# A change to a kernel

A Trainium2 kernel in raw Bass. Each change is traced through the code before it is run; then its result is given, and at the end why.

## The inputs

The reference program's inputs, by name, type and shape:

~~~text
x: float32 [6250, 256]
src: int32 [100000]
dst: int32 [100000]
edge_attr_16: float32 [100000, 16]
edge_attr_4: float32 [100000, 4]
L0_gnn_W_n: float32 [256, 256]
L0_gnn_attn_l: float32 [8, 32, 4]
L0_gnn_attn_r: float32 [8, 32, 4]
L0_gnn_attn_m: float32 [8, 16, 4]
L1_gnn_pW0: float32 [256, 256]
L1_gnn_pb0: float32 [256]
L1_gnn_lW0: float32 [256, 256]
L1_gnn_lb0: float32 [256]
L1_gnn_rW0: float32 [256, 256]
L1_gnn_pW1: float32 [256, 256]
L1_gnn_pb1: float32 [256]
L1_gnn_lW1: float32 [256, 256]
L1_gnn_lb1: float32 [256]
L1_gnn_rW1: float32 [256, 256]
L1_gnn_pW2: float32 [256, 256]
L1_gnn_pb2: float32 [256]
L1_gnn_lW2: float32 [256, 256]
L1_gnn_lb2: float32 [256]
L1_gnn_rW2: float32 [256, 256]
L1_gnn_ln_w: float32 [256]
L1_gnn_ln_b: float32 [256]
~~~

## The kernel

This version passes the check below. Parts that the changes do not touch are left out, as marked.

~~~python
import numpy as np
import concourse.bass as bass
from concourse import mybir
from contextlib import ExitStack
from itertools import count
fp32 = mybir.dt.float32
int32 = mybir.dt.int32
ALU = mybir.AluOpType
ACT = mybir.ActivationFunctionType
AX = mybir.AxisListType
P = 128
N, E, D = 6250, 100000, 256
HEADS, HD, KINDS, FEATS = 8, 32, 4, 16
LAYERS = 3
BLOCKS = -(-N // P)
TILES = 7
CHUNK = TILES * P
CHUNKS = -(-E // CHUNK)
SLOTS = 4
ROUNDS = CHUNKS // SLOTS
assert CHUNKS == ROUNDS * SLOTS and ROUNDS % 2 == 0
TABLE = BLOCKS * P + P
# ... lines 23 to 26 left out
GROUP = 7
DELAY = 2
STARTS = [SUPER * q // GROUP for q in range(GROUP)]
GROUPS = BLOCKS // GROUP
assert BLOCKS == GROUP * GROUPS and CHUNKS == SUPER * SUPERS and SUPERS == GROUPS
HW = HD + 1
WIDE = HEADS * HW
ROW = WIDE + HEADS * KINDS
SUMC = WIDE + 1
# ... lines 36 to 44 left out
        self.sem, self.buffers = sem, buffers
    def done(self, n):
        return self.buffers + n + 1
    def free(self, n):
        return n + 1
def phase(nc, name, **sems):
    stack = ExitStack()
    made = Mem()
    made.of = {}
    name = f"{name}{next(PHASE_NUMBERS)}"
    for key, buffers in sems.items():
        sem = nc.alloc_semaphore(f"{name}_{key}")
        made.of[key] = sem if buffers is None else Count(sem, buffers)
        if buffers:
            nc.gpsimd.sem_inc(sem, buffers)
    handles = [c.sem if isinstance(c, Count) else c for c in made.of.values()]
    def clear():
        nc.clear_and_free_semaphores(handles)
        nc.all_engine_barrier()
    stack.callback(clear)
    nc.all_engine_barrier()
    return stack, stack.enter_context(nc.Block()), made.of
def hold(eng, sem, value):
    eng.wait_ge(sem, value)
    eng.nop(nofuse=True)
def group_rows(ap):
    return ap.rearrange("(g j p) d -> g p j d", p=P, j=GROUP)
def rounds(eng, body):
    with eng.Fori(0, ROUNDS - 1) as i:
# ... lines 74 to 77 left out
def setup(nc, m, a):
    stack, block, s = phase(nc, "setup", zeroed=0, iota=0, loaded=None, tr_w=0, wt_done=0, fold=0, done_v=0, dv=0, conv=0,
                            zrows=0, zstored=None, flag=0, flag_far=0, fstored=None,
                            odd=0, odd_sum=0, odd_max=0)
    with stack:
        @block.gpsimd
# ... lines 84 to 90 left out
        @block.sync
        def _(sp):
            def load(out, in_):
                sp.dma_start(out, in_).then_inc(s["loaded"], 16)
            load(m.w_node[:, :, 0:D], a["L0_gnn_W_n"].rearrange("(k p) n -> p k n", p=P))
            sp.wait_ge(s["zeroed"].sem, 1)
            for t in range(TILES):
                load(m.attn_edge[t * FEATS:(t + 1) * FEATS, t, :].rearrange("f (h n) -> f h n", n=KINDS),
                     a["L0_gnn_attn_m"].rearrange("h f t -> f h t"))
            for l in range(LAYERS):
                for half, w in ((0, f"L1_gnn_pW{l}"), (1, f"L1_gnn_rW{l}")):
                    load(m.w_pr[:, l, :, half * D:(half + 1) * D], a[w].rearrange("(k p) n -> p k n", p=P))
                for half, w in ((0, f"L1_gnn_pb{l}"), (1, f"L1_gnn_lb{l}")):
                    load(m.bias[:, l, half * D:(half + 1) * D], a[w][None, :].to_broadcast([P, D]))
                load(m.w_l[:, l], a[f"L1_gnn_lW{l}"].rearrange("(k p) n -> p k n", p=P))
# ... lines 106 to 121 stand in the diff
                act.dma_start(out, in_).then_inc(s["loaded"], 16)
            load(m.src[:], a["src"])
# ... lines 124 to 132 stand in the diff
                for h in range(HEADS):
                    at = (h % 4) * HD
                    col = side * HEADS * KINDS + h * KINDS
                    load(m.attn_diag[at:at + HD, h // 4, col:col + KINDS], a[w][h])
# ... lines 137 to 142 stand in the diff
            nc.vector.memset(m.eps_ln[:], LN_EPS)
            nc.vector.memset(m.ones[:], 1.0)
            nc.vector.memset(m.flags, -FAR)
            nc.vector.memset(m.run_max, 0.0)
            nc.vector.memset(m.carry[:], 0.0)
            nc.vector.memset(m.sums_out, 0.0).then_inc(s["dv"].sem, 1)
            dve.wait_ge(s["iota"].sem, 1)
            nc.vector.tensor_scalar(m.ident[:], m.step[:], 0.0, None, ALU.is_equal).then_inc(s["dv"].sem, 1)
            dve.wait_ge(s["loaded"], loads)
            nc.vector.tensor_copy(m.first_f, m.first_all).then_inc(s["conv"].sem, 1)
            dve.wait_ge(s["conv"].sem, 1)
            nc.vector.tensor_scalar(m.window_p[:], m.first_f, m.iota_p[:, 0:1], None, ALU.add)
            nc.vector.memset(m.shift_by[:], 0.0).then_inc(s["conv"].sem, 1)
            dve.wait_ge(s["conv"].sem, 2)
            nc.vector.tensor_tensor(m.shift_by[:, 1:CHUNKS], m.first_f[:, 1:CHUNKS], m.first_f[:, 0:CHUNKS - 1], ALU.subtract)
            nc.vector.tensor_tensor(m.dst_rel[:].rearrange("p (c t) -> p c t", t=TILES),
                                    m.dst.rearrange("p (c t) -> p c t", t=TILES),
                                    m.first_f[:, :, None].to_broadcast([P, CHUNKS, TILES]), ALU.subtract)
# ... lines 161 to 166 stand in the diff
            dve.wait_ge(s["odd"].sem, 1)
            nc.vector.tensor_tensor(m.odd_span, m.last_all, m.odd_span, ALU.is_ge).then_inc(s["odd"].sem, 1)
            dve.wait_ge(s["odd"].sem, 2)
            nc.vector.tensor_reduce(m.odd[:], m.odd_all, AX.X, ALU.add).then_inc(s["odd"].sem, 1)
            dve.wait_ge(s["tr_w"].sem, 1)
            for j in range(2):
                last = nc.vector.tensor_copy(m.w_nodeT[:, j, :], m.ps[:, j, 0:D])
            last.then_inc(s["wt_done"].sem, 1)
            dve.wait_ge(s["fold"].sem, 1)
            nc.vector.tensor_copy(m.w_node[:, :, D:D + 2 * HEADS * KINDS],
                                  m.ps[:, 2:4, 0:2 * HEADS * KINDS]).then_inc(s["done_v"].sem, 1)
            dve.wait_ge(s["odd_sum"].sem, 1)
            nc.vector.tensor_copy(m.irregular[:], m.ps[0:1, 4, 0:1]).then_inc(s["done_v"].sem, 1)
            dve.wait_ge(s["done_v"].sem, 2)
        @block.tensor
        def _(pe):
# ... lines 183 to 185 left out
            pe.wait_ge(s["dv"].sem, 2)
            for k in range(2):
                for j in range(2):
                    last = nc.tensor.transpose(m.ps[:, j, k * P:(k + 1) * P],
                                               m.w_node[:, k, j * P:(j + 1) * P], m.ident[:])
            last.then_inc(s["tr_w"].sem, 1)
            pe.wait_ge(s["wt_done"].sem, 1)
            for k in range(2):
                for j in range(2):
# ... lines 195 to 220 stand in the diff
            at = j * 2 + k
            last = nc.tensor.transpose(m.ps[:, at // 4, (at % 4) * P:(at % 4 + 1) * P],
                                       rows[:, j, k * P:(k + 1) * P], m.ident[:])
    return last
def copy_transposed(nc, m):
    return nc.scalar.activation(m.hT.rearrange("p j k n -> p (j k n)"),
                                m.ps[:, 0:4, :].rearrange("p b n -> p (b n)")[:, 0:GROUP * D], ACT.Copy)
# ... lines 228 to 243 stand in the diff
                pool.wait_ge(s["evac"].sem, s["evac"].done((g + 1) * GROUP - 1))
                group_dma(pool, table, g, m.table_rows, store=True).then_inc(s["stored"], 16)
                group_dma(pool, right, g, m.right_rows, store=True).then_inc(s["stored"], 16)
                pool.wait_ge(s["stored"], 32 * (g + 1))
# ... lines 248 to 258 stand in the diff
                    out = m.ps[:, 4 + j % 4, :]
                    nc.vector.tensor_copy(m.table_rows[:, j, 0:WIDE].rearrange("p (h c) -> p h c", c=HW)[:, :, 0:HD],
# ... lines 261 to 281 stand in the diff
                    for k in range(2):
# ... lines 283 to 288 stand in the diff
        for half in range(2):
            for k in range(SLOTS):
                c = (r * 2 + half) * SLOTS + k
                hold(pool, s["rows_used"].sem, s["rows_used"].free(c))
                if k == 0:
                    nc.gpsimd.tensor_copy(m.index[:, half, :], m.src[:, bass.ds((r * 2 + half) * batch, batch)]).then_inc(s["index"].sem, 1)
                    hold(pool, s["index"].sem, s["index"].done(r * 2 + half))
                for t in range(TILES):
                    at = k * TILES + t
                    pool.indirect_dma_start(m.ring[:, k, t, 0:cols], None, table,
                                            bass.IndirectOffsetOnAxis(ap=m.index[:, half, at:at + 1], axis=0)).then_inc(s[f"rows{k}"], 16)
def window(eng, m, c):
    return eng.value_load(m.first[0:1, bass.ds(c, 1)], min_val=0, max_val=BLOCKS * P - 1)
def store_window(sp, m, s, c, slot, table, cols):
    first = window(sp, m, c)
    sp.wait_ge(s["kept"].sem, s["kept"].done(c))
    sp.dma_start(table[bass.ds(first, P), 0:cols], m.sums_out[:, slot, 0:cols]).then_inc(s["stored"], 16)
    hold(sp, s["stored"], 16 * c + 16)
    sp.sem_inc(s["store"].sem, 1)
def one_hot_of(nc, dve, m, s, c, k, wait):
    dve.wait_ge(s["summed"].sem, s["summed"].free(c))
    nc.vector.tensor_scalar(m.shift_mat[:, k % 2, :], m.step[:], m.shift_by[:, bass.ds(c, 1)], None, ALU.is_equal)
    nc.vector.tensor_tensor(m.one_hot[:, k % 2], m.iota_row[:, None, :].to_broadcast([P, TILES, P]),
                            m.dst_rel[:, bass.ds(c * TILES, TILES)][:, :, None].to_broadcast([P, TILES, P]),
                            ALU.is_equal).then_inc(s["onehot"].sem, 1)
def sum_tiles(nc, m, k, cols, tiles):
    for t in tiles:
        last = nc.tensor.matmul(m.ps[:, 6 + k % 2, 0:cols], m.one_hot[:, k % 2, t, :], m.ring[:, k, t, 0:cols],
                                start=(t == 0), stop=False)
    return last
NODE_SEMS = dict(htrans=1, ht=1, proj=1, evac=1, relu=0, put=None, put_free=1)
def there(n):
    return not isinstance(n, int) or 0 <= n < BLOCKS
def supersteps(eng, chunk, first, second):
    def superstep(g, left):
        for j in range(SUPER):
            chunk(g * (SUPER // SLOTS) + j // SLOTS, j % SLOTS, left + SUPER - 1 - j)
            for q, start in enumerate(STARTS):
                if j == start:
                    first(g * GROUP + q - DELAY)
                if j == start + 1:
                    second(g * GROUP + q - DELAY)
    superstep(0, SUPER)
    with eng.Fori(1, SUPERS - 1) as g:
        superstep(g, SUPER)
    superstep(SUPERS - 1, 0)
    for n in range(BLOCKS - DELAY, BLOCKS + 2):
        first(n)
        second(n)
def blocks_alone(eng, first, second):
    for n in range(-1, 2):
        first(n)
        second(n)
    with eng.Fori(2, BLOCKS - 1) as n:
        first(n)
        second(n)
    for n in range(BLOCKS - 1, BLOCKS + 2):
        first(n)
# ... lines 347 to 351 left out
def transpose_block(nc, m, bank, rows):
    for k in range(2):
        last = nc.tensor.transpose(m.ps[:, bank, k * P:(k + 1) * P], rows[:, k * P:(k + 1) * P], m.ident[:])
    return last
def project_transposed(nc, act, m, s, n):
    act.wait_ge(s["htrans"].sem, s["htrans"].done(n))
    act.wait_ge(s["proj"].sem, s["proj"].free(n))
    nc.scalar.activation(m.b_hT[:], m.ps[:, 4, 0:D], ACT.Copy).then_inc(s["ht"].sem, 1)
def project_relu(nc, act, m, s, n):
    act.wait_ge(s["evac"].sem, s["evac"].done(n))
    nc.scalar.activation(m.b_msg[:], m.b_msg[:], ACT.Relu).then_inc(s["relu"].sem, 1)
def project_transpose(nc, pe, m, s, n):
    pe.wait_ge(s["h"].sem, s["h"].done(n))
    pe.wait_ge(s["ht"].sem, s["ht"].free(n))
    transpose_block(nc, m, 4, m.b_h).then_inc(s["htrans"].sem, 1)
def project_multiply(nc, pe, m, s, l, n):
    pe.wait_ge(s["ht"].sem, s["ht"].done(n))
    pe.wait_ge(s["evac"].sem, s["evac"].free(n))
    for k in range(2):
        last = nc.tensor.matmul(m.ps[:, 5, :], m.b_hT[:, k * P:(k + 1) * P], m.w_pr[:, l, k, :], start=(k == 0), stop=(k == 1))
    last.then_inc(s["proj"].sem, 1)
def project_bias(nc, dve, m, s, l, n):
# ... lines 374 to 376 left out
    nc.vector.tensor_tensor(of_block(m.root, n), m.ps[:, 5, D:2 * D], m.bias[:, l, D:2 * D], ALU.add).then_inc(s["evac"].sem, 1)
def project_store(sp, m, s, table, n):
    sp.wait_ge(s["relu"].sem, s["relu"].done(n))
    sp.dma_start(block_rows(table, n), m.b_msg[:]).then_inc(s["put"], 16)
    hold(sp, s["put"], 16 * n + 16)
    sp.sem_inc(s["put_free"].sem, 1)
def norm_statistics(nc, dve, m, s, rows, n):
    nc.vector.bn_stats(m.b_bn[:], rows).then_inc(s["stats"].sem, 1)
    hold(dve, s["stats"].sem, s["stats"].done(n))
    nc.vector.bn_aggr(m.b_mv[:], m.b_bn[:]).then_inc(s["mv"].sem, 1)
def norm_scale(nc, dve, m, s, n):
    dve.wait_ge(s["std"].sem, s["std"].done(n))
    nc.vector.reciprocal(m.b_rstd[:], m.b_std[:]).then_inc(s["rstd"].sem, 1)
    dve.wait_ge(s["rstd"].sem, s["rstd"].done(n))
    nc.vector.scalar_tensor_tensor(m.b_shift[:], m.b_mv[:, 0:1], -1.0, m.b_rstd[:], ALU.mult, ALU.mult).then_inc(s["shift"].sem, 1)
def norm_sqrt(nc, act, m, s, n):
    act.wait_ge(s["mv"].sem, s["mv"].done(n))
    nc.scalar.activation(m.b_std[:], m.b_mv[:, 1:2], ACT.Sqrt, bias=m.eps_ln[:, 0:1]).then_inc(s["std"].sem, 1)
def norm_apply(nc, act, m, s, rows, func, n):
    act.wait_ge(s["shift"].sem, s["shift"].done(n))
    act.wait_ge(s["h_free"].sem, s["h_free"].free(n))
    nc.scalar.activation(m.b_h[:], rows, func, bias=m.b_shift[:, 0:1], scale=m.b_rstd[:, 0:1]).then_inc(s["h"].sem, 1)
NORM_SEMS = dict(stats=0, mv=0, std=0, rstd=0, shift=0)
class AttentionNodes:
    sems = dict(NODE_SEMS, **NORM_SEMS, sums=None, floors=0, recips=0, norm=1, x1=1, x1_put=None, x1_free=1, h=1)
    @staticmethod
    def sync(nc, sp, m, a, s):
        def first(n):
            pass
        def second(n):
            if there(n - 2):
                project_store(sp, m, s, m.tables[0], n - 2)
            if there(n):
                sp.wait_ge(s["x1"].sem, s["x1"].done(n))
                sp.dma_start(block_rows(m.x1, n), m.b_o[:]).then_inc(s["x1_put"], 16)
                hold(sp, s["x1_put"], 16 * n + 16)
                sp.sem_inc(s["x1_free"].sem, 1)
            if there(n + 1):
                sp.wait_ge(s["x1"].sem, s["x1"].free(n + 1))
                sp.dma_start(m.b_sums[:, 0:SUMC], block_rows(m.sums, n + 1)).then_inc(s["sums"], 16)
                sp.dma_start(m.b_x[:], block_rows(a["x"], n + 1)).then_inc(s["sums"], 16)
        return first, second
    @staticmethod
    def tensor(nc, pe, m, s):
        def first(n):
# ... lines 422 to 428 left out
    def vector(nc, dve, m, s):
        def first(n):
# ... lines 431 to 434 left out
            dve.wait_ge(s["sums"], 32 * n + 32)
# ... lines 436 to 440 left out
            nc.vector.reciprocal(m.b_weight[:], m.b_weight[:]).then_inc(s["recips"].sem, 1)
# ... lines 442 to 444 left out
            nc.vector.tensor_tensor(m.b_o[:].rearrange("p (h c) -> p h c", c=HD), heads[:, :, 0:HD],
                                    m.b_weight[:, :, None].to_broadcast([P, HEADS, HD]), ALU.mult).then_inc(s["norm"].sem, 1)
            dve.wait_ge(s["norm"].sem, s["norm"].done(n))
            nc.vector.tensor_tensor(m.b_o[:], m.b_o[:], m.b_x[:], ALU.add).then_inc(s["x1"].sem, 1)
            hold(dve, s["x1"].sem, s["x1"].done(n))
# ... lines 450 to 455 left out
    def scalar(nc, act, m, s):
        def first(n):
# ... lines 458 to 467 left out
class LayerNodes:
    def __init__(self, l):
        self.l, self.final = l, l == LAYERS - 1
        self.sems = dict(agg=None, atrans=1, at=1, lmm=1, o=1, norm2=0, root2=0, floor=0, recip=0, h=1)
        if self.final:
            self.sems.update(NORM_SEMS, x1=None, y=0, aff=0, affb=0, out=1, put=None, put_free=1)
        else:
            self.sems.update(NODE_SEMS, ey=0, e1=0, er=0)
    def sync(self, nc, sp, m, a, s):
        def first(n):
            if self.final:
# ... lines 479 to 483 left out
                if there(n):
                    sp.dma_start(m.b_x[:], block_rows(m.x1, n)).then_inc(s["x1"], 16)
        def second(n):
            if not self.final and there(n - 2):
                project_store(sp, m, s, m.tables[self.l + 1], n - 2)
            if there(n + 1):
                sp.wait_ge(s["atrans"].sem, s["atrans"].free(n + 1))
                sp.dma_start(m.b_sums[:, 0:D], block_rows(m.agg_dram, n + 1)).then_inc(s["agg"], 16)
        return first, second
    def tensor(self, nc, pe, m, s):
        def first(n):
# ... lines 495 to 500 left out
        def second(n):
            if there(n):
                pe.wait_ge(s["at"].sem, s["at"].done(n))
                pe.wait_ge(s["o"].sem, s["o"].free(n))
                for k in range(2):
                    last = nc.tensor.matmul(m.ps[:, 2, 0:D], m.b_aT[:, k * P:(k + 1) * P], m.w_l[:, self.l, k, :],
                                            start=(k == 0), stop=(k == 1))
                last.then_inc(s["lmm"].sem, 1)
# ... lines 509 to 511 left out
    def vector(self, nc, dve, m, s):
        def first(n):
            if not self.final and there(n - 2):
                project_bias(nc, dve, m, s, self.l + 1, n - 2)
        def second(n):
            if there(n):
                dve.wait_ge(s["lmm"].sem, s["lmm"].done(n))
                nc.vector.scalar_tensor_tensor(m.b_o[:], m.ps[:, 2, 0:D], m.inv_deg[:, bass.ds(n, 1)], of_block(m.root, n),
                                               ALU.mult, ALU.add).then_inc(s["o"].sem, 1)
# ... lines 521 to 523 left out
            nc.vector.tensor_scalar(m.b_norm[:], m.b_norm[:], NORM_EPS, -1.0, ALU.max, ALU.mult).then_inc(s["floor"].sem, 1)
            dve.wait_ge(s["floor"].sem, s["floor"].done(n))
            nc.vector.reciprocal(m.b_inv_norm[:], m.b_norm[:]).then_inc(s["recip"].sem, 1)
            if not self.final:
                dve.wait_ge(s["ey"].sem, s["ey"].done(n))
                nc.vector.tensor_scalar(m.b_ey[:], m.b_ey[:], 1.0, -1.0, ALU.add, ALU.mult).then_inc(s["e1"].sem, 1)
                dve.wait_ge(s["e1"].sem, s["e1"].done(n))
                nc.vector.reciprocal(m.b_ey[:], m.b_ey[:]).then_inc(s["er"].sem, 1)
                dve.wait_ge(s["er"].sem, s["er"].done(n))
                dve.wait_ge(s["htrans"].sem, s["htrans"].free(n))
                nc.vector.scalar_tensor_tensor(m.b_h[:], m.b_o[:], m.b_inv_norm[:, 0:1], m.b_ey[:], ALU.mult, ALU.mult).then_inc(s["h"].sem, 1)
            else:
                dve.wait_ge(s["recip"].sem, s["recip"].done(n))
                nc.vector.tensor_scalar(m.b_ey[:], m.b_o[:], m.b_inv_norm[:, 0:1], -1.0, ALU.mult, ALU.mult).then_inc(s["y"].sem, 1)
                hold(dve, s["y"].sem, s["y"].done(n))
# ... lines 539 to 541 left out
                nc.vector.tensor_tensor(m.b_h[:], m.b_h[:], m.ln_w[:], ALU.mult).then_inc(s["aff"].sem, 1)
# ... lines 543 to 545 left out
                dve.wait_ge(s["x1"], 16 * n + 16)
                nc.vector.tensor_tensor(m.b_h[:], m.b_h[:], m.b_x[:], ALU.add).then_inc(s["out"].sem, 1)
        return first, second
    def scalar(self, nc, act, m, s):
        def first(n):
# ... lines 551 to 558 left out
        def second(n):
            if there(n):
# ... lines 561 to 563 left out
                nc.scalar.activation(m.b_norm[:], m.b_norm2[:], ACT.Sqrt).then_inc(s["root2"].sem, 1)
                if not self.final:
                    act.wait_ge(s["recip"].sem, s["recip"].done(n))
                    nc.scalar.activation(m.b_ey[:], m.b_o[:], ACT.Exp, scale=m.b_inv_norm[:, 0:1]).then_inc(s["ey"].sem, 1)
# ... lines 568 to 571 left out
def nodes_alone(nc, m, a, name, nodes):
    stack, block, s = phase(nc, name, **nodes.sems)
# ... lines 574 to 586 left out
def layer(nc, m, a, l):
    nodes = LayerNodes(l)
    stack, block, s = phase(nc, f"layer{l}", rows0=None, rows1=None, rows2=None, rows3=None, index=0, rows_used=SLOTS,
                            onehot=0, summed=2, kept=2, stored=None, store=2, **nodes.sems)
# ... lines 591 to 627 left out
def attention(nc, m, a):
    nodes = AttentionNodes
    stack, block, s = phase(nc, "attend", rows0=None, rows1=None, rows2=None, rows3=None, index=0, rows_used=SLOTS,
                            edges0=None, edges1=None, edges2=None, edges3=None, oht=0, right=SLOTS, kinds=1, masked=0, red=0, leaky=SLOTS,
                            xt=1, fwd=2, bwd=SLOTS, mt=1, drop=1, diff=1, expd=0, fallen=2, weighed=0,
                            onehot=0, summed=2, scaled=2, kept=2, stored=None, store=2, **nodes.sems)
# ... lines 634 to 647 left out
    with stack:
# ... lines 649 to 652 left out
        def _(sp):
            def load(i, k):
                c = i * SLOTS + k
                first = window(sp, m, c)
                sp.wait_ge(s["right"].sem, s["right"].free(c))
                sp.wait_ge(s["leaky"].sem, s["leaky"].free(c))
                sp.wait_ge(s["bwd"].sem, s["bwd"].free(c))
                sem = s[f"edges{k}"]
                sp.dma_start(m.dst_bc[:, k, :], a["dst_edges"][bass.ds(c, 1)].to_broadcast([P, CHUNK])).then_inc(sem, 16)
                sp.dma_start(m.right[:, k, :], m.right_dram[bass.ds(first, P)]).then_inc(sem, 16)
                sp.dma_start(m.e_featT[:, k, :], featT[bass.ds(c, 1)].rearrange("o f e -> (o f) e")).then_inc(sem, 16)
                sp.dma_start(m.e_mask[:, k, :], mask[bass.ds(c, 1)].rearrange("o p n -> (o p) n")).then_inc(sem, 16)
                sp.dma_start(m.flags[:, k, 0:CHUNK], m.flag_rows[bass.ds(c, 1)].to_broadcast([HEADS, CHUNK])).then_inc(sem, 16)
# ... lines 666 to 673 left out
        def _(pe):
            def to_heads(i, k):
# ... lines 676 to 678 left out
                for t in range(TILES):
                    last = nc.tensor.transpose(m.ps[0:HEADS, 1 + t // 4, (t % 4) * P:(t % 4 + 1) * P],
                                               m.score[:, k % 2, t, :], m.ident[:])
                last.then_inc(s["xt"].sem, 1)
            def scores(i, k):
# ... lines 684 to 689 left out
                for t in range(TILES):
                    last = nc.tensor.matmul(m.ps[:, 0, t * 32:(t + 1) * 32], m.one_hotT[:, t * P:(t + 1) * P],
                                            m.right[:, k, :], start=False, stop=(t == TILES - 1))
                last.then_inc(s["right"].sem, 1)
            def to_edges(i, k):
# ... lines 695 to 697 left out
                hold(pe, s["drop"].sem, s["drop"].done(c))
                nc.tensor.matmul(m.ps[:, 3, FALL:FALL + HEADS], m.drop[:, 0:1].to_broadcast([HEADS, P]),
                                 m.ident[0:HEADS, 0:HEADS], start=True, stop=True)
                for t in range(TILES):
                    last = nc.tensor.transpose(m.ps[:, 3, t * HEADS:(t + 1) * HEADS],
                                               m.seg_max[:, t * P:(t + 1) * P], m.ident[0:HEADS, 0:HEADS])
                last.then_inc(s["mt"].sem, 1)
            def step(score, weigh, total):
# ... lines 706 to 720 left out
                if total:
                    sum_tiles(nc, m, k, SUMC, range(TILES - 1, TILES)).then_inc(s["rows_used"].sem, 1)
# ... lines 723 to 727 left out
        def _(dve):
            def step(score, weigh, total):
# ... lines 730 to 736 left out
                if total:
# ... lines 738 to 740 left out
                    nc.vector.tensor_tensor(ring_heads[k][:, :, :, 0:HD], ring_heads[k][:, :, :, 0:HD],
                                            ring_heads[k][:, :, :, HD:HW].to_broadcast([P, TILES, HEADS, HD]),
                                            ALU.mult).then_inc(s["weighed"].sem, 1)
                if weigh:
# ... lines 745 to 747 left out
                    nc.vector.tensor_tensor_scan(m.run_max[:, bslot, :], m.flags[:, bk, 0:CHUNK],
                                                 m.ps[0:HEADS, 1:3, :].rearrange("p b n -> p (b n)")[:, 0:CHUNK],
                                                 m.run_max[:, 1 - bslot, CHUNK - 1:CHUNK], ALU.add, ALU.max).then_inc(s["fwd"].sem, 1)
# ... lines 751 to 755 left out
                if score:
                    dve.wait_ge(s["right"].sem, s["right"].done(ac))
                    dve.wait_ge(s[f"rows{ak}"], 16 * TILES * (ai + 1))
                    nc.vector.tensor_tensor(m.kinds, m.ps[:, 0, 0:TILES * 32].rearrange("p (t c) -> p t c", c=32),
                                            m.ring[:, ak, :, WIDE:ROW], ALU.add).then_inc(s["kinds"].sem, 1)
# ... lines 761 to 764 left out
                if score:
# ... lines 766 to 768 left out
                    nc.vector.tensor_tensor(kinds4, kinds4, mask4, ALU.mult).then_inc(s["masked"].sem, 1)
# ... lines 770 to 780 left out
                if score:
                    dve.wait_ge(s["red"].sem, s["red"].done(ac))
                    nc.vector.scalar_tensor_tensor(m.score[:, aslot], m.score0, SLOPE, m.score0, ALU.mult, ALU.max).then_inc(s["leaky"].sem, 1)
                if weigh:
                    nc.vector.memset(m.ring[:, bk, :, WIDE:SUMC], 1.0)
            def rescale(i, k):
# ... lines 787 to 791 left out
                nc.vector.tensor_tensor(m.carry[:, 0:WIDE].rearrange("p (h c) -> p h c", c=HW),
                                        m.sums_out[:, slot, 0:WIDE].rearrange("p (h c) -> p h c", c=HW),
                                        m.fall[:, k % 2, :, None].to_broadcast([P, HEADS, HW]), ALU.mult).then_inc(s["scaled"].sem, 1)
            pipeline(dve, step, nodes.vector(nc, dve, m, s))
        @block.scalar
        def _(act):
            def keep(c, parity):
# ... lines 799 to 801 left out
                nc.scalar.activation(m.sums_out[:, parity, 0:SUMC], m.ps[:, 6 + parity, 0:SUMC], ACT.Copy).then_inc(s["kept"].sem, 1)
            def step(score, weigh, total):
# ... lines 804 to 806 left out
                if weigh:
# ... lines 808 to 810 left out
                    nc.scalar.activation(ring_heads[k][:, :, :, HD], m.diff, ACT.Exp, scale=1.0 / 3.0).then_inc(s["expd"].sem, 1)
                    act.wait_ge(s["scaled"].sem, s["scaled"].free(c))
                    nc.scalar.activation(m.fall[:, k % 2, :], m.ps[:, 3, FALL:FALL + HEADS], ACT.Exp, scale=1.0 / 3.0).then_inc(s["fallen"].sem, 1)
# ... lines 814 to 816 left out
def any_tile(nc, m, a, name, cols, table, into, attend):
    stack, block, s = phase(nc, name, edges=None, edges_free=1, index=0, got=None, scores=0, sT=0, sTc=0, rowmax=0,
# ... lines 819 to 822 left out
    with stack:
        @block.sync
        def _(sp):
            with sp.Fori(0, tiles) as t:
                sp.wait_ge(s["edges_free"].sem, s["edges_free"].free(t))
                sp.dma_start(m.g_dst_bc, m.dst_tiles[bass.ds(t, 1)].to_broadcast([P, P])).then_inc(s["edges"], 16)
# ... lines 829 to 831 left out
        def _(pool):
            with pool.Fori(0, tiles) as t:
                hold(pool, s["uniq"].sem, s["uniq"].done(t))
# ... lines 835 to 845 left out
                hold(pool, s["merged"].sem, s["merged"].done(t))
                pool.indirect_dma_start(into, bass.IndirectOffsetOnAxis(ap=m.g_once, axis=0), m.g_old[:, 0:width], None,
                                        bounds_check=TABLE - 1, oob_is_err=False).then_inc(s["put"], 16)
# ... lines 849 to 851 left out
        def _(pe):
            with pe.Fori(0, tiles) as t:
                if attend == "max":
# ... lines 855 to 860 left out
                    for h in range(HEADS):
                        last = nc.tensor.matmul(m.ps[:, 2 + h // 4, (h % 4) * P:(h % 4 + 1) * P],
                                                m.ident[0:HEADS, h:h + 1].to_broadcast([HEADS, P]), m.g_scoreT,
                                                start=True, stop=True)
                    last.then_inc(s["rowmax"].sem, 1)
# ... lines 866 to 871 left out
        def _(dve):
            with dve.Fori(0, tiles) as t:
# ... lines 874 to 891 left out
                if attend == "max":
# ... lines 893 to 899 left out
                    nc.vector.scalar_tensor_tensor(m.g_score, m.g_score0, SLOPE, m.g_score0, ALU.mult, ALU.max).then_inc(s["ready"].sem, 1)
# ... lines 901 to 907 left out
                    nc.vector.tensor_tensor(m.g_wide, wide, m.g_masked[:, None, :].to_broadcast([P, HEADS, P]), ALU.add).then_inc(s["same"].sem, 1)
# ... lines 909 to 911 left out
                else:
                    if weigh:
# ... lines 914 to 917 left out
                        nc.vector.memset(m.g_kinds, 0.0).then_inc(s["first"].sem, 1)
                        dve.wait_ge(s["expd"].sem, s["expd"].done(t))
                        heads = m.g_rows[:, 0:WIDE].rearrange("p (h c) -> p h c", c=HW)
                        link(nc.vector.tensor_tensor(heads[:, :, 0:HD], heads[:, :, 0:HD],
                                                     heads[:, :, HD:HW].to_broadcast([P, HEADS, HD]), ALU.mult))
                    nc.vector.memset(m.g_kinds, 0.0).then_inc(s["ready"].sem, 1)
                    dve.wait_ge(s["summed"].sem, s["summed"].done(t))
                    width = SUMC if weigh else D
                    nc.vector.tensor_tensor(m.g_old[:, 0:width], m.g_old[:, 0:width], m.ps[:, 0, 0:width], ALU.add).then_inc(s["merged"].sem, 1)
                hold(dve, s["edges_free"].sem, s["edges_free"].done(t))
        if weigh:
            @block.scalar
            def _(act):
                with act.Fori(0, tiles) as t:
                    act.wait_ge(s["first"].sem, s["first"].done(t))
                    nc.scalar.activation(m.g_rows[:, 0:WIDE].rearrange("p (h c) -> p h c", c=HW)[:, :, HD],
                                         m.g_score, ACT.Exp, scale=1.0 / 3.0).then_inc(s["expd"].sem, 1)
def load_destinations(nc, m, a):
    stack, block, s = phase(nc, "dests", loaded=None)
    with stack:
        @block.sync
# ... lines 939 to 941 left out
def any_start(nc, m, a, table, cols, value):
    stack, block, s = phase(nc, "fill", filled=0, stored=None)
    with stack:
        @block.vector
        def _(dve):
            nc.vector.memset(m.g_old[:, 0:cols], value).then_inc(s["filled"].sem, 1)
        @block.sync
        def _(sp):
            sp.wait_ge(s["filled"].sem, 1)
            for b in range(BLOCKS + 1):
                sp.dma_start(table[b * P:(b + 1) * P], m.g_old[:, 0:cols]).then_inc(s["stored"], 16)
            sp.wait_ge(s["stored"], 16 * (BLOCKS + 1))
def build(nc, a):
# ... lines 955 to 957 left out
    m.table0 = dram("attention_table", BLOCKS * P, ROW)
    m.right_dram = dram("right_scores", TABLE, HEADS * KINDS)
    m.sums = dram("attention_sums", TABLE, SUMC)
    m.agg_dram = dram("message_sums", TABLE, D)
    m.tables = [dram(f"message_table{l}", BLOCKS * P, D) for l in range(LAYERS)]
    m.x1 = dram("x_after_attention", BLOCKS * P, D)
    m.max_dram = dram("score_maxima", TABLE, HEADS)
    m.flag_dram = dram("run_flags", CHUNKS * CHUNK)
    m.dst_tiles = a["dst_edges"].rearrange("c (t e) -> (c t) e", e=P)
    m.flag_rows = m.flag_dram.rearrange("(c n) -> c n", n=CHUNK)
    with ExitStack() as ctx:
        def sb(name, shape, dt=fp32):
            return ctx.enter_context(nc.sbuf_tensor(name, shape, dt))
# ... lines 971 to 974 left out
        m.eps_ln = sb("eps_ln", [P, 1])
        m.ones = sb("ones", [P, 1])
        m.odd = sb("odd", [P, 1])
        m.irregular = sb("irregular", [1, 1], int32)
        m.w_node = sb("w_node", [P, 2, D + 64])
        m.attn_diag = sb("attn_diag", [P, 2, 64])
        m.attn_edge = sb("attn_edge", [TILES * FEATS, TILES, HEADS * KINDS])
        m.w_pr = sb("w_pr", [P, LAYERS, 2, 2 * D])
        m.w_l = sb("w_l", [P, LAYERS, 2, D])
        m.bias = sb("bias", [P, LAYERS, 2 * D])
# ... lines 985 to 988 left out
        m.first = sb("chunk_first", [1, CHUNKS], int32)
        m.window_p = sb("window_p", [P, CHUNKS])
        m.shift_by = sb("shift_by", [P, CHUNKS])
        m.inv_deg = sb("inv_deg", [P, BLOCKS])
        m.root = sb("root", [P, BLOCKS, D])
        m.index = sb("index", [P, 2, SLOTS * TILES], int32)
        m.one_hot = sb("one_hot", [P, 2, TILES, P])
        m.shift_mat = sb("shift_mat", [P, 2, P])
        m.sums_out_t = sb("sums_out", [P, 2, SUMC])
        m.sums_out = m.sums_out_t[:]
        m.carry = sb("carry", [P, SUMC])
# ... lines 1000 to 1012 stand in the diff
        m.b_h = sb("block_h", [P, D])
        m.b_hT = sb("block_hT", [P, D])
        m.b_aT = sb("block_aT", [P, D])
        m.b_ey = sb("block_ey", [P, D])
        m.b_msg = sb("block_msg", [P, D])
        m.b_bn = sb("block_bn", [P, 6])
        m.b_mv = sb("block_mv", [P, 2])
        m.b_weight = sb("block_weight", [P, HEADS])
        m.b_std = sb("block_std", [P, 1])
        m.b_rstd = sb("block_rstd", [P, 1])
        m.b_shift = sb("block_shift", [P, 1])
        m.b_norm2 = sb("block_norm2", [P, 1])
        m.b_norm = sb("block_norm", [P, 1])
        m.b_inv_norm = sb("block_inv_norm", [P, 1])
        m.b_degree = sb("block_degree", [P, 1])
# ... lines 1028 to 1034 stand in the diff
        assert ring_cols >= size + GROUP * (ROW + 32)
        at = [0]
        def part(space, cols, dt=fp32):
            view = space[:, at[0]:at[0] + cols]
            at[0] += cols
            return view if dt is fp32 else view.bitcast(dt)
        m.w_nodeT = part(ring, 2 * D).rearrange("p (j n) -> p j n", j=2)
        m.dst = part(ring, CHUNKS * TILES, int32)
        m.lin_a = part(ring, CHUNKS * TILES, int32)
        m.lin_b = part(ring, CHUNKS * TILES, int32)
# ... lines 1045 to 1057 stand in the diff
        m.dst_bc = part(work, SLOTS * CHUNK, int32).rearrange("p (k e) -> p k e", k=SLOTS)
        m.e_featT = part(work, SLOTS * P)[0:TILES * FEATS].rearrange("p (k e) -> p k e", k=SLOTS)
        m.run_max = part(work, 2 * CHUNK)[0:HEADS].rearrange("p (k e) -> p k e", k=2)
        m.seg_max = part(work, CHUNK)[0:HEADS]
        m.flags = part(work, SLOTS * (CHUNK + 1))[0:HEADS].rearrange("p (k e) -> p k e", k=SLOTS)
        m.e_mask = part(work, SLOTS * TILES * KINDS).rearrange("p (k e) -> p k e", k=SLOTS)
        m.right = part(work, SLOTS * HEADS * KINDS).rearrange("p (k e) -> p k e", k=SLOTS)
        m.kinds = part(work, TILES * 32).rearrange("p (t c) -> p t c", t=TILES)
        m.score0 = part(work, TILES * HEADS).rearrange("p (t c) -> p t c", t=TILES)
        m.score = part(work, 2 * TILES * HEADS).rearrange("p (k t c) -> p k t c", k=2, t=TILES)
        m.diff = part(work, TILES * HEADS).rearrange("p (t c) -> p t c", t=TILES)
        at[0] = 0
        m.g_scores = root[:, 0:CHUNKS * TILES * HEADS].rearrange("p (t h) -> p t h", h=HEADS)
        m.g_rows, m.g_old = part(work, ROW), part(work, SUMC)
        m.g_same, m.g_masked = part(work, P), part(work, P)
        m.g_dst_bc = part(work, P, int32)
        m.g_featT = part(work, P)[0:FEATS]
        m.g_scoreT = part(work, P)[0:HEADS]
        m.g_wide = part(work, HEADS * P).rearrange("p (h e) -> p h e", h=HEADS)
        m.g_mask, m.g_right, m.g_kinds = part(work, KINDS), part(work, 32), part(work, 32)
        m.g_score0, m.g_score, m.g_max = part(work, HEADS), part(work, HEADS), part(work, HEADS)
        m.g_src, m.g_dst, m.g_once = part(work, 1, int32), part(work, 1, int32), part(work, 1, int32)
        m.g_dstf, m.g_dups = part(work, 1), part(work, 1)
        m.dst_all = part(work, CHUNKS * TILES, int32)
# ... lines 1082 to 1088 stand in the diff
                layer(nc, m, a, l)
        with nc.Else():
# ... lines 1091 to 1096 stand in the diff
                any_start(nc, m, a, m.agg_dram, D, 0.0)
                load_destinations(nc, m, a)
                any_tile(nc, m, a, f"any{l}", D, m.tables[l], m.agg_dram, None)
                nodes_alone(nc, m, a, f"nodes{l}", LayerNodes(l))
def kernel(**inputs):
    import concourse.bacc as _bacc
    from concourse import mybir as _mybir
    from concourse.bass_utils import run_bass_kernel_spmd as _run
    rows = CHUNKS * CHUNK
    def padded(x, n, fill):
# ... lines 1107 to 1110 left out
    floor = np.zeros((1, CHUNKS + 1), np.int32)
    for g in range(SUPERS):
        for q, start in enumerate(STARTS):
            floor[0, g * SUPER + start + 2] = (g * GROUP + q - DELAY + 2) * P
    arrays = {"chunk_floor": floor[:, 0:CHUNKS]}
    for name, value in inputs.items():
        value = np.asarray(value)
        if name == "x":
            arrays[name] = padded(value, BLOCKS * P, 0)
        elif name == "src":
            arrays[name] = padded(value, rows, 0).reshape(-1, P).T
        elif name == "dst":
            line = padded(value, rows, BLOCKS * P - 1)
# ... lines 1124 to 1126 left out
            arrays["dst_edges"] = line.reshape(CHUNKS, CHUNK)
            arrays["chunk_first"] = line[0::CHUNK].reshape(1, CHUNKS)
            arrays["chunk_last"] = line[CHUNK - 1::CHUNK].reshape(1, CHUNKS)
# ... lines 1130 to 1133 left out
        elif name == "edge_attr_4":
            arrays[name] = padded(value, rows, 0).reshape(CHUNKS, TILES, P, KINDS).transpose(0, 2, 1, 3).reshape(CHUNKS, P, TILES * KINDS)
            arrays["mask_tiles"] = padded(value, rows, 0).reshape(-1, P, KINDS)
# ... lines 1137 to 1141 left out
    a["out"] = nc.dram_tensor("out", (BLOCKS * P, D), _mybir.dt.float32, kind="ExternalOutput").ap()
# ... lines 1143 to 1145 left out
~~~

## The check

Each version is built for the chip and then run in the instruction-level simulator with its race detector on. The run must end, and the outputs must be finite and agree with the reference within bounds. A version can fail by a data race, a semaphore race, a deadlock, NaN or inf, wrong values, a read of memory that it has not written, or a refusal by the build. The simulator fills memory that was never written with NaN and refuses most reads of bytes that still belong to an earlier tile.

## Change 1, to the kernel above

~~~diff
--- before.py
+++ after.py
@@ -106,16 +106,11 @@
             load(m.ln_w[:], a["L1_gnn_ln_w"][None, :].to_broadcast([P, D]))
             load(m.ln_b[:], a["L1_gnn_ln_b"][None, :].to_broadcast([P, D]))
             sp.wait_ge(s["zrows"].sem, 1)
-            for table, row in ((m.sums, SUMC), (m.agg_dram, D)):
-                for b in range(0, BLOCKS + 1, GROUP):
-                    n = min(GROUP, BLOCKS + 1 - b)
-                    sp.dma_start(table[b * P:(b + n) * P].rearrange("(j p) d -> p j d", p=P),
-                                 m.zeros[:, 0:n * row].rearrange("p (j d) -> p j d", d=row)).then_inc(s["zstored"], 16)
-            sp.dma_start(m.right_dram[BLOCKS * P:TABLE], m.zeros[:, 0:HEADS * KINDS]).then_inc(s["zstored"], 16)
+            sp.dma_start(m.right_dram[BLOCKS * P:TABLE], m.zeros).then_inc(s["zstored"], 16)
             sp.wait_ge(s["flag_far"].sem, 1)
             sp.dma_start(m.flag_dram.rearrange("(p n) -> p n", p=P), m.lin_f).then_inc(s["fstored"], 16)
             sp.wait_ge(s["fstored"], 16)
-            sp.wait_ge(s["zstored"], 16 * (2 * -(-(BLOCKS + 1) // GROUP) + 1))
+            sp.wait_ge(s["zstored"], 16)
         @block.scalar
         def _(act):
             def load(out, in_):
@@ -124,9 +119,9 @@
             load(m.dst, a["dst"])
             load(m.lin_a, a["dst_line"])
             load(m.lin_b, a["dst_line_before"])
-            load(m.first[:], a["chunk_first"])
+            load(m.first[:, 1:CHUNKS], a["chunk_first"][:, 1:CHUNKS])
             load(m.last_all, a["chunk_last"].to_broadcast([P, CHUNKS]))
-            load(m.first_all, a["chunk_first"].to_broadcast([P, CHUNKS]))
+            load(m.first_all[:, 1:CHUNKS], a["chunk_first"][:, 1:CHUNKS].to_broadcast([P, CHUNKS - 1]))
             load(m.floor_all, a["chunk_floor"].to_broadcast([P, CHUNKS]))
             act.wait_ge(s["zeroed"].sem, 1)
             for side, w in ((0, "L0_gnn_attn_l"), (1, "L0_gnn_attn_r")):
@@ -137,6 +132,8 @@
         loads = 16 * (1 + TILES + 5 * LAYERS + 2 + 8 + 2 * HEADS)
         @block.vector
         def _(dve):
+            nc.vector.memset(m.first[:, 0:1], 0)
+            nc.vector.memset(m.first_all[:, 0:1], 0)
             nc.vector.memset(m.attn_edge[:], 0.0)
             nc.vector.memset(m.attn_diag[:], 0.0).then_inc(s["zeroed"].sem, 1)
             nc.vector.memset(m.zeros, 0.0).then_inc(s["zrows"].sem, 1)
@@ -161,6 +158,7 @@
             nc.vector.tensor_tensor(m.lin_f, m.lin_a, m.lin_b, ALU.not_equal).then_inc(s["flag"].sem, 1)
             dve.wait_ge(s["flag"].sem, 1)
             nc.vector.tensor_scalar(m.lin_f, m.lin_f, -FAR, None, ALU.mult).then_inc(s["flag_far"].sem, 1)
+            nc.vector.tensor_scalar(m.odd_gap, m.shift_by[:], float(P), None, ALU.is_gt)
             nc.vector.tensor_tensor(m.odd_line, m.lin_a, m.lin_b, ALU.is_lt)
             nc.vector.tensor_tensor(m.odd_floor, m.first_all, m.floor_all, ALU.is_lt)
             nc.vector.tensor_scalar(m.odd_span, m.first_all, float(P), None, ALU.add).then_inc(s["odd"].sem, 1)
@@ -195,26 +193,6 @@
                     last = nc.tensor.matmul(m.ps[:, 2 + k, 0:2 * HEADS * KINDS], m.w_nodeT[:, j, k * P:(k + 1) * P],
                                             m.attn_diag[:, j, :], start=(j == 0), stop=(j == 1))
             last.then_inc(s["fold"].sem, 1)
-def ln_vector(nc, dve, m, s, x, g):
-    for j in range(GROUP):
-        last = nc.vector.bn_stats(m.bn[:, j, :], x[:, j, :])
-    last.then_inc(s["ln_stats"].sem, 1)
-    hold(dve, s["ln_stats"].sem, s["ln_stats"].done(g))
-    for j in range(GROUP):
-        last = nc.vector.bn_aggr(m.mv[:, j, :], m.bn[:, j, :])
-    last.then_inc(s["ln_mv"].sem, 1)
-    dve.wait_ge(s["ln_sqrt"].sem, s["ln_sqrt"].done(g))
-    nc.vector.reciprocal(m.rstd[:], m.std[:]).then_inc(s["ln_rstd"].sem, 1)
-    dve.wait_ge(s["ln_rstd"].sem, s["ln_rstd"].done(g))
-    nc.vector.scalar_tensor_tensor(m.shift[:], m.mv[:, :, 0], -1.0, m.rstd[:], ALU.mult, ALU.mult).then_inc(s["ln_shift"].sem, 1)
-def ln_scalar_sqrt(nc, act, m, s, g):
-    act.wait_ge(s["ln_mv"].sem, s["ln_mv"].done(g))
-    nc.scalar.activation(m.std[:], m.mv[:, :, 1], ACT.Sqrt, bias=m.eps_ln[:, 0:1]).then_inc(s["ln_sqrt"].sem, 1)
-def ln_scalar_apply(nc, act, m, s, x, out, func, g):
-    act.wait_ge(s["ln_shift"].sem, s["ln_shift"].done(g))
-    for j in range(GROUP):
-        last = nc.scalar.activation(out[:, j, :], x[:, j, :], func, bias=m.shift[:, j:j + 1], scale=m.rstd[:, j:j + 1])
-    last.then_inc(s["h"].sem, 1)
 def transpose_group(nc, m, rows):
     for j in range(GROUP):
         for k in range(2):
@@ -228,16 +206,24 @@
 def group_dma(eng, ap, g, tile, store=False):
     rows = ap[bass.ds(g, 1)].rearrange("o p j d -> (o p) j d")
     return eng.dma_start(rows, tile) if store else eng.dma_start(tile, rows)
+def groups(eng, norm, project):
+    norm(0, 0, 0)
+    with eng.Fori(0, GROUPS // 2) as r:
+        for b in range(2):
+            norm(r * 2 + b + 1, 1 - b, r + b)
+            project(r * 2 + b, b)
+    project(GROUPS - 1, (GROUPS - 1) % 2)
 def node_features(nc, m, a):
-    stack, block, s = phase(nc, "nodes", x=None, ln_stats=0, ln_mv=0, ln_sqrt=0, ln_rstd=0, ln_shift=0, h=1, trans=1, ht=1,
+    stack, block, s = phase(nc, "nodes", x0=None, x1=None, ln_stats=0, ln_mv=0, ln_sqrt=0, ln_rstd=0, ln_shift=0, h=2, trans=2, ht=1,
                             mm=GROUP, evac=4, stored=None, out_free=1, zero=0)
     x_g, table, right = group_rows(a["x"]), group_rows(m.table0), group_rows(m.right_dram[0:BLOCKS * P])
     with stack:
         @block.sync
         def _(sp):
-            with sp.Fori(0, GROUPS) as g:
+            def load(g, b, turn):
                 sp.wait_ge(s["h"].sem, s["h"].free(g))
-                group_dma(sp, x_g, g, m.x_in[:]).then_inc(s["x"], 16)
+                group_dma(sp, x_g, g, m.x_in[:, b]).then_inc(s[f"x{b}"], 16)
+            groups(sp, load, lambda g, b: None)
         @block.gpsimd
         def _(pool):
             with pool.Fori(0, GROUPS) as g:
@@ -248,11 +234,21 @@
                 pool.sem_inc(s["out_free"].sem, 1)
         @block.vector
         def _(dve):
-            nc.vector.memset(m.table_rows, 0.0).then_inc(s["zero"].sem, 1)
-            dve.wait_ge(s["zero"].sem, 1)
-            with dve.Fori(0, GROUPS) as g:
-                dve.wait_ge(s["x"], 16 * g + 16)
-                ln_vector(nc, dve, m, s, m.x_in, g)
+            def norm(g, b, turn):
+                dve.wait_ge(s[f"x{b}"], 16 * turn + 16)
+                for j in range(GROUP):
+                    last = nc.vector.bn_stats(m.bn[:, b, j, :], m.x_in[:, b, j, :])
+                last.then_inc(s["ln_stats"].sem, 1)
+                hold(dve, s["ln_stats"].sem, s["ln_stats"].done(g))
+                for j in range(GROUP):
+                    last = nc.vector.bn_aggr(m.mv[:, b, j, :], m.bn[:, b, j, :])
+                last.then_inc(s["ln_mv"].sem, 1)
+                dve.wait_ge(s["ln_sqrt"].sem, s["ln_sqrt"].done(g))
+                nc.vector.reciprocal(m.rstd[:, b, :], m.std[:, b, :]).then_inc(s["ln_rstd"].sem, 1)
+                dve.wait_ge(s["ln_rstd"].sem, s["ln_rstd"].done(g))
+                nc.vector.scalar_tensor_tensor(m.shift[:, b, :], m.mv[:, b, :, 0], -1.0, m.rstd[:, b, :],
+                                               ALU.mult, ALU.mult).then_inc(s["ln_shift"].sem, 1)
+            def project(g, b):
                 dve.wait_ge(s["out_free"].sem, s["out_free"].free(g))
                 for j in range(GROUP):
                     dve.wait_ge(s["mm"].sem, s["mm"].done(g * GROUP + j))
@@ -261,21 +257,31 @@
                                           out[:, 0:D].rearrange("p (h c) -> p h c", c=HD))
                     nc.vector.tensor_copy(m.table_rows[:, j, WIDE:ROW], out[:, D:D + 32])
                     nc.vector.tensor_copy(m.right_rows[:, j, :], out[:, D + 32:D + 64]).then_inc(s["evac"].sem, 1)
+            nc.vector.memset(m.table_rows, 0.0).then_inc(s["zero"].sem, 1)
+            dve.wait_ge(s["zero"].sem, 1)
+            groups(dve, norm, project)
         @block.scalar
         def _(act):
-            with act.Fori(0, GROUPS) as g:
-                ln_scalar_sqrt(nc, act, m, s, g)
+            def norm(g, b, turn):
+                act.wait_ge(s["ln_mv"].sem, s["ln_mv"].done(g))
+                nc.scalar.activation(m.std[:, b, :], m.mv[:, b, :, 1], ACT.Sqrt, bias=m.eps_ln[:, 0:1]).then_inc(s["ln_sqrt"].sem, 1)
+                act.wait_ge(s["ln_shift"].sem, s["ln_shift"].done(g))
                 act.wait_ge(s["trans"].sem, s["trans"].free(g))
-                ln_scalar_apply(nc, act, m, s, m.x_in, m.h, ACT.Relu, g)
+                for j in range(GROUP):
+                    last = nc.scalar.activation(m.h[:, b, j, :], m.x_in[:, b, j, :], ACT.Relu,
+                                                bias=m.shift[:, b, j:j + 1], scale=m.rstd[:, b, j:j + 1])
+                last.then_inc(s["h"].sem, 1)
+            def project(g, b):
                 act.wait_ge(s["trans"].sem, s["trans"].done(g))
                 act.wait_ge(s["mm"].sem, s["mm"].free((g + 1) * GROUP - 1))
                 copy_transposed(nc, m).then_inc(s["ht"].sem, 1)
+            groups(act, norm, project)
         @block.tensor
         def _(pe):
-            with pe.Fori(0, GROUPS) as g:
+            def project(g, b):
                 pe.wait_ge(s["h"].sem, s["h"].done(g))
                 pe.wait_ge(s["ht"].sem, s["ht"].free(g))
-                transpose_group(nc, m, m.h).then_inc(s["trans"].sem, 1)
+                transpose_group(nc, m, m.h[:, b]).then_inc(s["trans"].sem, 1)
                 pe.wait_ge(s["ht"].sem, s["ht"].done(g))
                 for j in range(GROUP):
                     pe.wait_ge(s["evac"].sem, s["evac"].free(g * GROUP + j) if j >= 4 else s["evac"].done(g * GROUP - 1))
@@ -283,6 +289,7 @@
                         last = nc.tensor.matmul(m.ps[:, 4 + j % 4, 0:D + 64], m.hT[:, j, k, :], m.w_node[:, k, :],
                                                 start=(k == 0), stop=(k == 1))
                     last.then_inc(s["mm"].sem, 1)
+            groups(pe, lambda g, b, turn: None, project)
 def gather_chunks(nc, pool, m, s, cols, table):
     batch = SLOTS * TILES
     with pool.Fori(0, ROUNDS // 2) as r:
@@ -1000,13 +1007,14 @@
         m.fall = sb("fall", [P, 2, HEADS])
         m.drop = sb("drop", [HEADS, 1])
         root = m.root[:].rearrange("p b c -> p (b c)")
-        m.x_in = root[:, 0:GROUP * D].rearrange("p (j c) -> p j c", c=D)
-        m.h = root[:, GROUP * D:2 * GROUP * D].rearrange("p (j c) -> p j c", c=D)
-        m.bn = sb("bn", [P, GROUP, 6])
-        m.mv = sb("mv", [P, GROUP, 2])
-        m.std = sb("std", [P, GROUP])
-        m.rstd = sb("rstd", [P, GROUP])
-        m.shift = sb("shift", [P, GROUP])
+        size = GROUP * D
+        m.x_in = root[:, 0:2 * size].rearrange("p (k j c) -> p k j c", k=2, c=D)
+        m.h = root[:, 2 * size:4 * size].rearrange("p (k j c) -> p k j c", k=2, c=D)
+        m.bn = sb("bn", [P, 2, GROUP, 6])
+        m.mv = sb("mv", [P, 2, GROUP, 2])
+        m.std = sb("std", [P, 2, GROUP])
+        m.rstd = sb("rstd", [P, 2, GROUP])
+        m.shift = sb("shift", [P, 2, GROUP])
         m.b_sums = sb("block_sums", [P, SUMC])
         m.b_x = sb("block_x", [P, D])
         m.b_o = sb("block_o", [P, D])
@@ -1028,7 +1036,6 @@
         ring_cols = SLOTS * TILES * ROW
         ring = sb("ring", [P, ring_cols])
         m.ring = ring[:].rearrange("p (k t c) -> p k t c", k=SLOTS, t=TILES)
-        size = GROUP * D
         m.hT = ring[:, 0:size].rearrange("p (j k n) -> p j k n", j=GROUP, k=2)
         m.table_rows = ring[:, size:size + GROUP * ROW].rearrange("p (j c) -> p j c", c=ROW)
         m.right_rows = ring[:, size + GROUP * ROW:size + GROUP * (ROW + 32)].rearrange("p (j c) -> p j c", c=32)
@@ -1045,13 +1052,14 @@
         m.lin_f = part(ring, CHUNKS * TILES)
         m.first_all = part(ring, CHUNKS, int32)
         m.first_f = part(ring, CHUNKS)
-        m.zeros = part(ring, GROUP * SUMC)
+        m.zeros = part(ring, HEADS * KINDS)
         m.last_all = part(ring, CHUNKS, int32)
         m.floor_all = part(ring, CHUNKS, int32)
-        m.odd_all = part(ring, CHUNKS * TILES + 2 * CHUNKS)
+        m.odd_all = part(ring, CHUNKS * TILES + 3 * CHUNKS)
         m.odd_line = m.odd_all[:, 0:CHUNKS * TILES]
         m.odd_span = m.odd_all[:, CHUNKS * TILES:CHUNKS * TILES + CHUNKS]
-        m.odd_floor = m.odd_all[:, CHUNKS * TILES + CHUNKS:]
+        m.odd_floor = m.odd_all[:, CHUNKS * TILES + CHUNKS:CHUNKS * TILES + 2 * CHUNKS]
+        m.odd_gap = m.odd_all[:, CHUNKS * TILES + 2 * CHUNKS:]
         work = sb("attention_work", [P, CHUNK * 4 + SLOTS * (2 * CHUNK + 1 + P + TILES * KINDS + HEADS * KINDS) + TILES * (32 + 4 * HEADS)])
         at[0] = 0
         m.one_hotT = part(work, CHUNK)
@@ -1082,7 +1090,7 @@
         m.ps = ctx.enter_context(nc.psum_tensor("ps", [P, 8, 512], fp32))
         setup(nc, m, a)
         node_features(nc, m, a)
-        irregular = nc.values_load(m.irregular[0:1, 0:1], min_val=0, max_val=CHUNKS * (CHUNK + 2 * P))
+        irregular = nc.values_load(m.irregular[0:1, 0:1], min_val=0, max_val=CHUNKS * (CHUNK + 3 * P))
         with nc.If(irregular < 1):
             attention(nc, m, a)
             for l in range(LAYERS):
@@ -1091,6 +1099,7 @@
             load_destinations(nc, m, a)
             any_start(nc, m, a, m.max_dram, HEADS, -FAR)
             any_tile(nc, m, a, "anymax", ROW, m.table0, m.max_dram, "max")
+            any_start(nc, m, a, m.sums, SUMC, 0.0)
             any_tile(nc, m, a, "anysum", ROW, m.table0, m.sums, "sum")
             nodes_alone(nc, m, a, "attnodes", AttentionNodes)
             for l in range(LAYERS):
~~~

### Trace

1. Hunks in order.
   - Sync setup: the zero stores to `m.sums` and `m.agg_dram` go; one store of `m.zeros` to `right_dram` stays; the `zstored` wait becomes 16.
   - Scalar setup: `m.first` and `m.first_all` load columns 1:112 only.
   - Vector setup: memsets of column 0 of both; a new `m.odd_gap` from `m.shift_by`.
   - The `ln_*` helpers are removed; `groups` is added.
   - `node_features`: `x0`, `x1`, `h=2`, `trans=2`; sync, vector, scalar and tensor bodies become norm/project with two buffers.
   - Allocations: `x_in`, `h`, `bn`, `mv`, `std`, `rstd`, `shift` doubled; `size` moved up; `zeros` is 32 columns; `odd_all` gains 112.
   - `values_load` bound is 3 * P; `any_start` for `m.sums` in the irregular path.

2. Constants: BLOCKS = 49, GROUPS = 7, CHUNKS = 112, SUPER = 16, SUMC = 265, TABLE = 6400.

3. Setup store. `m.zeros` is [P, 32] and `m.right_dram[BLOCKS * P:TABLE]` is 128 rows of 32, so the shapes agree. One DMA gives 16, which is the wait.

4. Do the `loaded` totals still agree? The two shortened loads are still one DMA each, so `loads` keeps its value. Source [1, 111] broadcast to [P, 111] meets a [P, 111] destination. The bytes are disjoint from the column the memsets write.

5. Is `first_all[:, 0:1]` complete when the vector engine reads it in `tensor_copy(m.first_f, m.first_all)`? The Trainium skill's Vector page warns that program order alone does not make a same-engine read-after-write safe. The memset stands before the `attn_diag` memset that carries `then_inc(s["zeroed"])`. Scalar runs `act.wait_ge(s["zeroed"].sem, 1)` before its attention loads, and those count toward `loads`. The vector engine passes `dve.wait_ge(s["loaded"], loads)` before the copy. The queue is strict FIFO, and ident and other work lie between too. Ordered. `m.first` is read only in later phases, after the all-engine barrier.

6. `odd_gap` reads `m.shift_by`, written by `tensor_tensor(m.shift_by[:, 1:CHUNKS], ...)` with no increment of its own. Is that a stale read? After it come the `dst_rel` op and the `lin_f` not_equal op with `then_inc(s["flag"])`; `dve.wait_ge(s["flag"].sem, 1)` follows. Then the `lin_f` scale runs, then `odd_gap`. The wait on a later instruction of the same FIFO engine stands between, and so do whole instructions. Closed. The reduce over `odd_all` comes after `odd` reaches 2, whose increments follow `odd_gap`.

7. Slices of `odd_all`: 784 + 336 = 1120 columns; line 0:784, span 784:896, floor 896:1008, gap 1008:1120. All 1120 are written before the reduce. Sum over 128 partitions is at most 143360; the new bound is 112 * (896 + 384) = 143360. Exact.

8. Ring parts in setup: 512 + 4*784 + 112 + 112 + 32 + 112 + 112 + 1120 = 5248 columns, against 4*7*296 = 8288. Fits.

9. Who now writes every row of `m.sums` and `m.agg_dram` that a block reads on the regular path? `store_window` writes 128 rows at `first`. Chunk 0 has first 0, so row 0 is covered. Where first[c] - first[c-1] exceeds 128, `odd_gap` sends the run to the other path; a shift of exactly 128 leaves no hole. The last chunk must hold the pad destination 6271, because `line` is padded with BLOCKS * P - 1, and `odd_span` requires it to be below first + 128. So windows cover rows 0 to 6271. The highest window row is under 6400.

10. Are those rows written when a block is read mid-pipeline? Block n+1 is read by `second(n)` at j = start + 1. The floor at chunk start + 2 is (n + 2) * P. First read: q = 1, n = -1, block 0 at j = 3; floor at chunk 4 is 128, so chunks 0 to 3 cover rows 0 to 127 and no later window touches them. A middle one: g = 3, q = 2 (start 4), n = 21, block 22 at j = 5; chunk 54 has floor 23*128 = 2944, and block 22 ends at row 2943. Rows below first[c] being final is the same condition as those rows being written, given no gap. The attention pipeline's step lag is in left-out lines.

11. Chunk 0 with first 0: `window_p`, `dst_rel` and `shift_by` all derive from `first_f`, and `window` reads `m.first`, whose column 0 is 0 also. The right scores are loaded from row 0, so everything agrees. A chunk reaching beyond row 127 would be flagged by `odd_span`.

12. Irregular path: `any_start(..., m.sums, SUMC, 0.0)` stores 50 blocks, all 6400 rows, before "anysum". `g_old` has SUMC columns and does not overlap `dst_all`. `agg_dram` already has its own fill per layer.

13. `groups` by hand: norm(0,0,0); r = 0: norm(1,1,0), project(0,0), norm(2,0,1), project(1,1); r = 1: norm(3,1,1), project(2,0), norm(4,0,2), project(3,1); r = 2: norm(5,1,2), project(4,0), norm(6,0,3), project(5,1); last project(6,0). Seven of each, buffer g % 2, turn g // 2.

14. Loads: `h` starts at 2 and `free(g)` = g + 1. g = 0 and 1 issue at once; g = 2 waits for 3, after scalar applied group 0. Could two DMAs share one semaphore in flight? x0's second load follows `h` of group 0, which follows the vector wait for x0 at 16. No. Waits are x0: 16, 32, 48, 64; x1: 16, 32, 48.

15. Reuse of `m.h[:, b]`: scalar waits `trans.free(g)` = g + 1. At g = 2 that is 3, transposes of group 0 done. PE waits `h.done(g)` = g + 3. At g = 6: 9 = 2 + 7. Correct.

16. Statistics buffers. `rstd[:, 0]` and `shift[:, 0]` at g = 2 are written after x0 reaches 32, whose load waited for `h` of group 0, so scalar's reads are over. `mv[:, b]` reads by scalar end before `ln_sqrt`, which vector waited on. `std` is rewritten by scalar after it waited `ln_shift` of the older group. The `bn` read is held by `ln_stats`.

17. Deadlock? Scalar order is norm 0, norm 1, project 0, norm 2. Vector project 0 needs `mm`, which needs `ht` from scalar project 0, which needs norm 1; vector norm 1 precedes its project 0. Vector norm 2 waits on scalar norm 2, which comes after scalar project 0. Scalar project 0 needs `trans` 3 and `mm` 7: PE gives the first, the second is initial. At g = 1, `mm.free(13)` = 14 is met when PE ends group 0, which needs vector evacuations in project 0, issued before vector norm 2. No cycle. PE project 6: `evac.done(41)` = 46 = 4 + 42 evacuations. Reached.

18. PSUM: transposes into banks 0 to 3 wait for `ht.free(g)`, after scalar's copy; banks 4 to 7 keep the `evac` counts. Nothing moves there.

19. Memory: `x_in` and `h` use 7168 of root's 12544 columns; the small tiles grow about 308 bytes per partition. `size` is assigned before its uses. The removed helpers have no printed caller left.

20. Weighing: no fault was found. The riskiest new access is the block read of `m.sums` rows no longer zeroed; it is closed by `m.odd_gap` together with the zeroed first column and the floor test. The double-buffered node loop counts through to the end. The forecast is that it passes.

Verdict before the run: it passes the check (chance of passing: 88 in 100).

### Result

The version passed the check.

## Why change 1 passed

A near version failed with a semaphore race:

~~~text
SemaphoreRace: DVE (I-297) waits for semaphore $100 nodes1_x >= 16, which can be met by SP (I-234) (incremented it to 16) and also by SP (I-251) (incremented it to 32): on hardware the wait may pass after either.
~~~

From that version to this one:

~~~diff
--- before.py
+++ after.py
@@ -208,12 +208,12 @@
     return eng.dma_start(rows, tile) if store else eng.dma_start(tile, rows)
 def groups(eng, norm, project):
-    norm(0, 0)
+    norm(0, 0, 0)
     with eng.Fori(0, GROUPS // 2) as r:
         for b in range(2):
-            norm(r * 2 + b + 1, 1 - b)
+            norm(r * 2 + b + 1, 1 - b, r + b)
             project(r * 2 + b, b)
     project(GROUPS - 1, (GROUPS - 1) % 2)
 def node_features(nc, m, a):
-    stack, block, s = phase(nc, "nodes", x=None, ln_stats=0, ln_mv=0, ln_sqrt=0, ln_rstd=0, ln_shift=0, h=2, trans=2, ht=1,
+    stack, block, s = phase(nc, "nodes", x0=None, x1=None, ln_stats=0, ln_mv=0, ln_sqrt=0, ln_rstd=0, ln_shift=0, h=2, trans=2, ht=1,
                             mm=GROUP, evac=4, stored=None, out_free=1, zero=0)
     x_g, table, right = group_rows(a["x"]), group_rows(m.table0), group_rows(m.right_dram[0:BLOCKS * P])
@@ -221,7 +221,7 @@
         @block.sync
         def _(sp):
-            def load(g, b):
+            def load(g, b, turn):
                 sp.wait_ge(s["h"].sem, s["h"].free(g))
-                group_dma(sp, x_g, g, m.x_in[:, b]).then_inc(s["x"], 16)
+                group_dma(sp, x_g, g, m.x_in[:, b]).then_inc(s[f"x{b}"], 16)
             groups(sp, load, lambda g, b: None)
         @block.gpsimd
@@ -235,6 +235,6 @@
         @block.vector
         def _(dve):
-            def norm(g, b):
-                dve.wait_ge(s["x"], 16 * g + 16)
+            def norm(g, b, turn):
+                dve.wait_ge(s[f"x{b}"], 16 * turn + 16)
                 for j in range(GROUP):
                     last = nc.vector.bn_stats(m.bn[:, b, j, :], m.x_in[:, b, j, :])
@@ -263,5 +263,5 @@
         @block.scalar
         def _(act):
-            def norm(g, b):
+            def norm(g, b, turn):
                 act.wait_ge(s["ln_mv"].sem, s["ln_mv"].done(g))
                 nc.scalar.activation(m.std[:, b, :], m.mv[:, b, :, 1], ACT.Sqrt, bias=m.eps_ln[:, 0:1]).then_inc(s["ln_sqrt"].sem, 1)
@@ -290,5 +290,5 @@
                                                 start=(k == 0), stop=(k == 1))
                     last.then_inc(s["mm"].sem, 1)
-            groups(pe, lambda g, b: None, project)
+            groups(pe, lambda g, b, turn: None, project)
 def gather_chunks(nc, pool, m, s, cols, table):
     batch = SLOTS * TILES
~~~

The easiest place to break is the first two loads of `node_features`. With `h=2`, `s["h"].free(0)` and `s["h"].free(1)` are 1 and 2, both met at once, so two DMAs into the two halves of `m.x_in` are in flight together.

`group_dma(sp, x_g, g, m.x_in[:, b]).then_inc(s[f"x{b}"], 16)` gives each half its own semaphore, and `dve.wait_ge(s[f"x{b}"], 16 * turn + 16)` counts that half alone. The second `x0` load, group 2, waits for `h` at 3. That value follows the vector wait for `x0` at 16, so one semaphore has at most one load in flight.

The near version kept one `x` and waited `16 * g + 16`. Its message shows DVE (I-297) waiting for 16 on `nodes1_x`, which SP (I-234) and SP (I-251) can each meet; they are likely the loads of groups 0 and 1. The message supplies the rule that a wait must not be meetable by an increment that it did not count and that is ordered neither after the wait nor after the increments that it counted. The Trainium skill's DMA page gives the chip's reason: engine completions of a later DMA can fill the count of an earlier one.

The removed zero fill is covered separately: `m.odd_gap` sends windows that leave a hole to the other path.

The trace in hindsight. The forecast was right. Step 14 decided it: it asked whether two DMAs could share one semaphore in flight and answered from `h` and the `x0` wait, which is the fault that the near version's message names. Steps 13, 15 and 17 support it with turns, counts and order that recount correctly.



Step 10 rested partly on left-out lines, the lag of the attention pipeline, and said so. If the check took the regular path, the pass settles that doubt for its inputs, along with unwritten rows of `m.sums` and `m.agg_dram` there. Which path of `nc.If(irregular < 1)` the check took is not printed, so either path may be one that was not run. Step 20 ranked the sums rows as riskiest, while the near version's run shows the load semaphore failing.

To carry over. When a load loop gains a second buffer, count how many DMAs can be in flight on each semaphore before the first consumer wait, and where that wait counts only some of them, give each buffer its own semaphore with a per-buffer turn count.
